# Moving the dense/sparse edge boundary from 428 to 492 tiles, and resizing the dense accumulator and the sparse ring to match

A Trainium2 kernel in raw Bass, reviewed for correctness before it was run.

## The reference

~~~python
import numpy as np
import jax
import jax.numpy as jnp
def _softmax(x, axis=-1):
    return jax.nn.softmax(x, axis=axis)
def _gelu(x):
    return jax.nn.gelu(x, approximate=True)
def _silu(x):
    return jax.nn.silu(x)
def _sigmoid(x):
    return jax.nn.sigmoid(x)
def _layernorm(x, axis=-1, eps=1e-05):
    m = jnp.mean(x, axis=axis, keepdims=True)
    v = jnp.var(x, axis=axis, keepdims=True)
    return (x - m) / jnp.sqrt(v + eps)
def _scatter_add(tgt, idx, src, axis=0):
    return tgt.at[idx].add(src)
def _segment_sum(src, seg, n):
    return jax.ops.segment_sum(src, seg, n)
kernel_name = 'mk_gnn_resnorm_d1_gnn_r8_4d5555'
def setup_inputs(seed: int=0):
    np.random.seed(seed)
    _w = jnp.asarray
    def _rec_inputs():
        import jax
        import jax.numpy as jnp
        _gk = jax.random.key(seed)
        x = -0.000202 + 1 * jax.random.normal(jax.random.fold_in(_gk, 1), (12500, 128), jnp.float32)
        src = jax.random.randint(jax.random.fold_in(_gk, 2), (200000,), 0, 12500, jnp.int32)
        dst = jnp.minimum((12500 * jax.random.uniform(jax.random.fold_in(_gk, 3), (200000,)) ** 2.0).astype(jnp.int32), 99999)
        _o = jnp.argsort(dst, stable=True)
        src = src[_o]
        dst = dst[_o]
        edge_type_9 = jax.random.randint(jax.random.fold_in(_gk, 12), (200000,), 0, 9, jnp.int32)
        return (x, src, dst, edge_type_9)
    x, src, dst, edge_type_9 = _rec_inputs()
    def _L0_gnn_setup():
        import jax, jax.numpy as jnp
        import numpy as np
        NUM_EDGE_TYPES = 8
        HIDDEN = 128
        N_NODES = 6250
        N_EDGES = 75000
        def _gru_cell(x, h, W_ih, W_hh, b_ih, b_hh):
            H = h.shape[-1]
            gi = x @ W_ih.T + b_ih
            gh = h @ W_hh.T + b_hh
            i_r, i_z, i_n = (gi[:, :H], gi[:, H:2 * H], gi[:, 2 * H:])
            h_r, h_z, h_n = (gh[:, :H], gh[:, H:2 * H], gh[:, 2 * H:])
            r = jax.nn.sigmoid(i_r + h_r)
            z = jax.nn.sigmoid(i_z + h_z)
            n = jnp.tanh(i_n + r * h_n)
            return (1.0 - z) * n + z * h
        key = jax.random.key(seed)
        ks = jax.random.split(key, 10)
        H = HIDDEN
        h = jax.random.normal(ks[0], (N_NODES, H), dtype=jnp.float32)
        edge_index = jax.random.randint(ks[1], (2, N_EDGES), 0, N_NODES, dtype=jnp.int32)
        edge_type = jax.random.randint(ks[2], (N_EDGES,), 0, NUM_EDGE_TYPES + 1, dtype=jnp.int32)
        s = 1.0 / np.sqrt(H)
        W_msg = jax.random.uniform(ks[3], (H, H), jnp.float32, -s, s)
        b_msg = jax.random.uniform(ks[4], (H,), jnp.float32, -s, s)
        edge_embed = jax.random.normal(ks[5], (NUM_EDGE_TYPES + 1, H), dtype=jnp.float32)
        W_ih = jax.random.uniform(ks[6], (3 * H, H), jnp.float32, -s, s)
        W_hh = jax.random.uniform(ks[7], (3 * H, H), jnp.float32, -s, s)
        b_ih = jax.random.uniform(ks[8], (3 * H,), jnp.float32, -s, s)
        b_hh = jax.random.uniform(ks[9], (3 * H,), jnp.float32, -s, s)
        return {'h': h, 'edge_index': edge_index, 'edge_type': edge_type, 'num_nodes': N_NODES, 'W_msg': W_msg, 'b_msg': b_msg, 'edge_embed': edge_embed, 'W_ih': W_ih, 'W_hh': W_hh, 'b_ih': b_ih, 'b_hh': b_hh}
    _L0_gnn_all = _L0_gnn_setup()
    _L0_gnn_in = {k: v for k, v in _L0_gnn_all.items() if k in ('W_msg', 'b_msg', 'edge_embed', 'W_ih', 'W_hh', 'b_ih', 'b_hh')}
    del _L0_gnn_all
    return {'x': x, 'src': src, 'dst': dst, 'edge_type_9': edge_type_9, 'L0_gnn_W_msg': _L0_gnn_in['W_msg'], 'L0_gnn_b_msg': _L0_gnn_in['b_msg'], 'L0_gnn_edge_embed': _L0_gnn_in['edge_embed'], 'L0_gnn_W_ih': _L0_gnn_in['W_ih'], 'L0_gnn_W_hh': _L0_gnn_in['W_hh'], 'L0_gnn_b_ih': _L0_gnn_in['b_ih'], 'L0_gnn_b_hh': _L0_gnn_in['b_hh']}
def reference(x, src, dst, edge_type_9, L0_gnn_W_msg, L0_gnn_b_msg, L0_gnn_edge_embed, L0_gnn_W_ih, L0_gnn_W_hh, L0_gnn_b_ih, L0_gnn_b_hh):
    import jax
    import jax.numpy as jnp
    def _L0_gnn_ref(h, edge_index, edge_type, num_nodes, W_msg, b_msg, edge_embed, W_ih, W_hh, b_ih, b_hh):
        import jax, jax.numpy as jnp
        import numpy as np
        NUM_EDGE_TYPES = 8
        HIDDEN = 128
        N_NODES = 6250
        N_EDGES = 75000
        def _gru_cell(x, h, W_ih, W_hh, b_ih, b_hh):
            H = h.shape[-1]
            gi = x @ W_ih.T + b_ih
            gh = h @ W_hh.T + b_hh
            i_r, i_z, i_n = (gi[:, :H], gi[:, H:2 * H], gi[:, 2 * H:])
            h_r, h_z, h_n = (gh[:, :H], gh[:, H:2 * H], gh[:, 2 * H:])
            r = jax.nn.sigmoid(i_r + h_r)
            z = jax.nn.sigmoid(i_z + h_z)
            n = jnp.tanh(i_n + r * h_n)
            return (1.0 - z) * n + z * h
        src = edge_index[0]
        dst = edge_index[1]
        src_h = h[src] @ W_msg.T + b_msg
        emb = edge_embed[jnp.clip(edge_type, 0, NUM_EDGE_TYPES)]
        msg = src_h + emb
        messages = jax.ops.segment_sum(msg, dst, num_segments=num_nodes)
        h_new = _gru_cell(messages, h[:num_nodes], W_ih, W_hh, b_ih, b_hh)
        result = jnp.zeros_like(h).at[:num_nodes].set(h_new)
        return result
    edge_index = jnp.stack([src, dst])
    x = _layernorm(x + _L0_gnn_ref(x, edge_index, edge_type_9, 12500, L0_gnn_W_msg, L0_gnn_b_msg, L0_gnn_edge_embed, L0_gnn_W_ih, L0_gnn_W_hh, L0_gnn_b_ih, L0_gnn_b_hh), axis=-1)
    return x
_drawn_inputs = setup_inputs
def setup_inputs(seed=0):
    import zlib
    import numpy as np
    out = dict(_drawn_inputs(seed))
    spreads = {}
    factors = {'L0_gnn_b_ih': 5.821, 'L0_gnn_b_hh': 7.52}
    for name, (base, spread) in spreads.items():
        noise = np.random.default_rng([zlib.crc32(name.encode()), seed]).standard_normal(out[name].shape)
        drawn = base * np.exp(spread * noise) if base else spread * noise
        out[name] = jnp.asarray(drawn.astype(out[name].dtype))
    for name, factor in factors.items():
        out[name] = (out[name] * factor).astype(out[name].dtype)
    return out
~~~

## The kernel before

This version passed the check below.

Parts that the change does not touch are left out, as marked.

~~~python
import math
import concourse.bass as bass
from concourse import mybir
from contextlib import ExitStack
N, H, E, NT = 12500, 128, 200000, 9
P = 128
G = 4
TILES = 1564
T0 = 428
NG = TILES - T0
GROUPS = NG // G
EP = TILES * P
W = 96
D = 15
NB = 3
DB = D // NB
HI = 98
TAIL = N - (HI - 1) * P
BC = DB * HI
RING = 34
KB = 3
ROUNDS = TILES // RING
GP = 384
DP = 512
BN = 256
LOW0 = 3 * BN
CB0 = 5
DCAP = BN * CB0
R = 16 * BN
NBLK = (N + BN - 1) // BN
ACC = N + 100
DUMP = N
EPS = 1e-5
MARGIN = 130.0
PARTS = 4
XC = 14
XH = HI // XC
LEAD = 5
REST = 14
AHEAD = 3
STEPS = (2, 3)
SHIFT = 3
DW = DCAP + D + 1
XS = 3 * HI * H // 2
F32 = mybir.dt.float32
BF16 = mybir.dt.bfloat16
F16 = mybir.dt.float16
I32 = mybir.dt.int32
U16 = mybir.dt.uint16
ALU = mybir.AluOpType
ACT = mybir.ActivationFunctionType
AX = mybir.AxisListType.X
ET = mybir.EngineType
def place(rank):
    return N * (rank / E) ** 2
def width(g):
    r = min(E, T0 * P + 512 * (g + 1))
    nodes = 512 * 2.0 * N * r / (E * E)
    return min(W, 4 * math.ceil((nodes + 7.0 * math.sqrt(512.0) * nodes / 512 + 4) / 4))
def dense_groups():
    out, t = [], 0
    while t < T0:
        best = 1
        for k in (2, 3, 4, 5, 6, 8, 12, 16):
            r = (t + k) * P
            per_node = E * E / (2.0 * N * r)
            if place(r) - place(t * P) + 5.5 * math.sqrt(P * k) / per_node + 1 <= D - 1:
                best = k
        best = min(best, T0 - t)
        out.append((t, best))
        t += best
    while len(out) % 4:
        i = max(range(len(out)), key=lambda j: out[j][1])
        t, k = out[i]
        out[i:i + 1] = [(t, k - k // 2), (t + k - k // 2, k // 2)]
    return out
DG = dense_groups()
QUADS = len(DG) // 4
def runs():
    out = []
    for j, (t, k) in enumerate(DG):
        if out and out[-1][2] == k:
            out[-1][3] += 1
        else:
            out.append([j, t, k, 1])
    return out
STAGES = ("hh", "ms", "ih", "rz", "t2", "th", "yt", "turn", "bn", "sd", "ln")
SLOTS = (("hh", "ms"), ("ih", "rz"), ("t2", "th", "zero"), ("yt",), ("turn",), ("bn", "sd"), ("ln",))
def dense_units():
    units = []
    for q in range(QUADS + 1):
        for s in range(4):
            if q < QUADS:
                t, k = DG[4 * q + s]
                units += [(0.75, ("B", 4 * q + s, e)) for e in range(t, t + k)]
            if q:
                units.append((2.2, ("F", q - 1, s)))
        if q:
            units.append((0.0, ("A", q - 1)))
    return units
def schedule():
    units = dense_units()
    total = sum(w for w, _ in units)
    items, lb, ub, low, clear = [], [], [], LOW0, LOW0 + 4 * BN
    blocks = list(range(CB0, NBLK))
    done, spent, active, late = 0, 0.0, [], None
    def step(more):
        nonlocal done, low, clear
        out = []
        for a in list(active):
            slot = a.pop(0)
            for it in slot:
                if it[0] == "zero":
                    clear = max(clear, BN * (it[2] + 1) + R)
            out += slot
            if not a:
                active.remove(a)
        if late is None:
            free = not active
        else:
            free = len(active) < 2 and (not active or len(SLOTS) - len(active[-1]) >= SHIFT - 1)
        if free and blocks:
            b = blocks[0]
            if b < CB0 or more:
                blocks.pop(0)
                slots = [[(s, done, b) for s in slot if s != "zero" or b >= CB0] for slot in SLOTS]
                if b >= CB0:
                    low = BN * (b + 1)
                    if b == CB0:
                        slots[0].insert(0, ("merge",))
                    elif (BN * b - LOW0) % R == 0:
                        slots[0].insert(0, ("wrap", b))
                done += 1
                active.append(slots)
        return out
    for g in range(GROUPS):
        lb.append(float(low))
        ub.append(float(clear - W))
        top = place(min(E, T0 * P + 512 * (g + 1)))
        assert top + MARGIN < clear - W
        chunks = [[("G", g)]]
        if g == 0:
            chunks.append([("dzero",)])
        if 2 * g <= XC:
            xi = [("X", c, k) for c, k in ((2 * g - 2, 1), (2 * g, 0), (2 * g - 1, 1), (2 * g + 1, 0))
                  if 0 <= c < XC]
            chunks += [[it] for it in xi]
        if 4 <= 4 + g < R // BN:
            chunks.append([("clear", 4 + g)])
            clear = LOW0 + BN * (5 + g)
        while units and g >= LEAD and spent <= total * (g - LEAD) / (GROUPS - REST - LEAD):
            w, u = units.pop(0)
            spent += w
            chunks.append([u])
        if not units and late is None and low > DCAP:
            late = done
            blocks = list(range(CB0)) + blocks
        n = STEPS[late is not None]
        for c in range(n):
            ready = blocks and (top - MARGIN >= BN * (blocks[0] + 1) or g == GROUPS - 1)
            chunks[(len(chunks) * c) // n].extend(step(ready))
        for c in chunks:
            items += c
    assert not units and late is not None
    while active or blocks:
        items += step(True)
    return items, lb, ub, late
ITEMS, LB, UB, LATE = schedule()
WG = [width(g) for g in range(GROUPS)]
ORDER = [it[2] for it in ITEMS if it[0] == "hh"]
def updates_before():
    n, out = 0, {}
    for it in ITEMS:
        out[it] = n
        n += {"G": 1, "A": 8, "zero": 1, "clear": 1, "dzero": 1, "merge": 2, "wrap": 2}.get(it[0], 0)
    return out
BEFORE = updates_before()
def wing(i, slow):
    return 0 if slow or i < LATE else (i - LATE + 1) % 2
def before(i, slow):
    j = i - 1
    while j >= 0 and wing(j, slow) != wing(i, slow):
        j -= 1
    return j + 1
def gnn_kernel(nc, x, xT, srcT, dstT, dstG, dstD, dstE, typT, low, wmT, bmsg, emb, wihT, whhT, bih, bhh, out):
    ctx = ExitStack()
    with ctx:
        def sb(name, shape, dt=F32):
            return ctx.enter_context(nc.sbuf_tensor(name, shape, dt))
        def pb(name, shape):
            return ctx.enter_context(nc.psum_tensor(name, shape, F32))
        def sem(name):
            return ctx.enter_context(nc.semaphore(name))
        mem = sb("mem", [P, XS + 2 * (R + W) + 2 * DW])
        xs = mem[:, 0:XS].bitcast(BF16).rearrange("p (c h f) -> p c h f", c=3, h=HI)
        ring = mem[:, XS:XS + 2 * (R + W)].rearrange("p (a n) -> p a n", a=2)
        den = mem[:, XS + 2 * (R + W):XS + 2 * (R + W) + 2 * DW].rearrange("p (a n) -> p a n", a=2)
        whole = mem[:, 0:2 * ACC].rearrange("p (a n) -> p a n", a=2)
        bbufs = sb("bbufs", [P, 2, HI * 4 * D], F16)
        Bb = [bbufs[:, k, :].rearrange("p (h d) -> p h d", h=HI) for k in range(2)]
        bbuf = bbufs[:, :, :].rearrange("p a n -> p (a n)").bitcast(F32)
        x1 = bbuf[:, HI * 2 * D:HI * 2 * D + 2 * XH * H].rearrange("p (c h f) -> p c h f", c=2, h=XH)
        gI = bbuf[:, 0:1536].bitcast(I32).rearrange("p (j e) -> p j e", j=3)
        dstI = bbuf[:, 1536:1536 + TILES].bitcast(I32)
        typI = bbuf[:, 3100:3100 + TILES].bitcast(I32)
        hiI = bbuf[:, 4664:4664 + T0].bitcast(I32)
        loI = bbuf[:, 5092:5092 + T0].bitcast(I32)
        idx = sb("idx", [P, TILES], I32)
        rel = sb("rel", [P, GROUPS, G], F16)
        key = sb("key", [P, T0], F16)
        lo = sb("lo", [P, T0], F16)
        dre = sb("dre", [P, T0], F16)
        typ = sb("typ", [P, TILES], F16)
        gbI = sb("gbI", [1, GROUPS], I32)
        dbI = sb("dbI", [1, len(DG)], I32)
        chk = bbuf[0:1, 5520:5520 + GROUPS]
        vi = sb("vi", [1, 8])
        flag = sb("flag", [1, 1], I32)
        dbase = sb("dbase", [P, len(DG)])
        dmax = sb("dmax", [1, len(DG)])
        iota = sb("iota", [P, D * HI], F16)
        iotaF = sb("iotaF", [P, W])
        ident = sb("ident", [P, P])
        xg = sb("xg", [P, RING, H])
        ohs = sb("ohs", [P, AHEAD, G * W])
        lbF = ohs[0:1, :, :].rearrange("p a w -> p (a w)")[:, 0:3 * GROUPS].rearrange("p (a g) -> p a g", a=3)
        tohb = sb("tohb", [P, AHEAD, G, NT], BF16)
        ohk = sb("ohk", [P, KB, D * HI], BF16)
        ohl = sb("ohl", [P, KB, P], BF16)
# ... lines 230 to 260 left out
        g_d = nc.dram_tensor("g_scratch", (2 * GP,), F32, kind="Internal").ap()
        d_d = nc.dram_tensor("d_scratch", (2 * DP,), F32, kind="Internal").ap()
# ... lines 263 to 274 left out
        S = {n: sem(n) for n in names}
# ... lines 276 to 358 left out
        def _(v):
# ... lines 360 to 396 left out
            for _ in range(2):
                link(v.tensor_scalar(chk, g0, float(LOW0 + R), float(R), ALU.is_ge, ALU.mult))
                link(v.tensor_tensor(g0, g0, chk, ALU.subtract))
            more(v.tensor_scalar(gbI[:, :], g0, float(LOW0), None, ALU.subtract))
            v.wait_ge(S["s_bd2"], 16)
            v.wait_ge(S["s_idx"], 16)
# ... lines 403 to 433 left out
            def final(kind, i, b, slow, seen):
# ... lines 435 to 438 left out
                yT = yTs[k]
                o = (n0 - LOW0) % R
                t = tns[k][:, :, 0:n]
                xx = xb[:, i % 2, 0:n]
# ... lines 443 to 479 left out
            with v.If(bad == 0):
# ... lines 481 to 514 left out
                def consume(it):
# ... lines 516 to 543 left out
                    elif it[0] == "merge":
                        v.wait_ge(S["s_acc"], seen)
                        m = den[:, :, LOW0:DCAP]
                        v.tensor_tensor(m, m, ring[:, :, 0:DCAP - LOW0], ALU.add).then_inc(S["s_acc"], 1)
                        v.wait_ge(S["s_acc"], seen + 1)
                        v.memset(ring[:, :, 0:DCAP - LOW0], 0.0).then_inc(S["s_acc"], 1)
                    elif it[0] == "wrap":
                        v.wait_ge(S["s_acc"], seen)
# ... lines 552 to 607 left out
        def _(pe):
            pe.wait_ge(S["s_fl"], 1)
            bad = read_flag(ET.PE)
            def final(kind, i, b, slow, seen):
# ... lines 612 to 617 left out
                if kind == "hh":
                    if slow:
                        pe.wait_ge(S["s_main"], 1)
                    else:
                        pe.wait_ge(S["s_acc"], seen)
                    o = (n0 - LOW0) % R
                    sums = whole[:, :, n0:n0 + n] if slow else \
                        den[:, :, n0:n0 + n] if b < CB0 else ring[:, :, o:o + n]
                    if p:
                        pe.wait_ge(S["s_ln"], p)
# ... lines 628 to 792 left out
def kernel(x, src, dst, edge_type_9, L0_gnn_W_msg, L0_gnn_b_msg, L0_gnn_edge_embed, L0_gnn_W_ih,
# ... lines 794 to 796 left out
    from concourse.bass_utils import run_bass_kernel_spmd
    cut = T0 * P
    def lay(a):
        return np.ascontiguousarray(a)
# ... lines 801 to 827 left out
    args = [nc.dram_tensor(f"in_{k}", a.shape, mybir.dt.from_np(a.dtype), kind="ExternalInput").ap()
            for k, a in arrays.items()]
    out = nc.dram_tensor("out_0", (N, H), F32, kind="ExternalOutput").ap()
# ... lines 831 to 834 left out
~~~

## The change

The change sends 64 more edge tiles of the low, high-degree nodes through the dense count-matrix path, so there are fewer sparse groups of gathers and one-hot products. The dense accumulator grows by one 256-node block (`CB0 = 6`, `LOW0 = 4 * BN`). The sparse ring gives up one block (`R = 15 * BN`), which keeps the large `mem` tensor at the same size. The schedule, group widths and dense groups are all rederived from these constants.

~~~diff
--- before.py
+++ after.py
@@ -5,9 +5,9 @@
 N, H, E, NT = 12500, 128, 200000, 9
 P = 128
 G = 4
 TILES = 1564
-T0 = 428
+T0 = 492
 NG = TILES - T0
 GROUPS = NG // G
 EP = TILES * P
 W = 96
@@ -22,12 +22,12 @@
 ROUNDS = TILES // RING
 GP = 384
 DP = 512
 BN = 256
-LOW0 = 3 * BN
-CB0 = 5
+LOW0 = 4 * BN
+CB0 = 6
 DCAP = BN * CB0
-R = 16 * BN
+R = 15 * BN
 NBLK = (N + BN - 1) // BN
 ACC = N + 100
 DUMP = N
 EPS = 1e-5
~~~

## The check

The check is the build for the chip, then a run in the instruction-level simulator with its race detector on. The run must end, and the outputs must be finite and agree with the reference within bounds. The ways it can end:

A. it passes
B. a data race: two accesses to the same memory (SBUF, PSUM or DRAM) that nothing orders, a PSUM bank conflict among them
C. a semaphore race: a wait that different increments can meet, or an increment or clear that is not ordered with a wait and can change what the wait sees
D. deadlock or hang: instructions wait on each other for ever, whether the build finds the cycle, the simulator stops, or the run times out
E. NaN or inf turns up in an output or on the way
F. wrong values: finite, but they differ from the reference by more than the check allows
G. a read of memory that was never written or still holds another tile's data, or an access out of bounds
H. the build refuses the kernel: no space, an operand or instruction that the hardware rules do not allow, or a check of the builder such as low-precision accumulation
I. the chip stops the program with an error

## The review, before the run

**Derived sizes.**
- `NG` = 1072, so `GROUPS` = 268 exactly, below `GP` = 384. `lbF` needs 804 of the 1152 words in `ohs`.
- `DCAP` = 1536 and `DW` = 1552. `mem` is 18816 + 7872 + 3104 = 29792 words, the same as before, and `whole` needs 25200.
- `dense_groups()` admits k = 2 only up to about tile 473, so the last tiles become single-tile groups. `len(DG)` rises from about 112 to about 152, below `DP`.

**Node ranges.**
- `place(492*128)` is about 1239, between `LOW0` = 1024 and `DCAP` = 1536, with more than `MARGIN` on both sides.
- The first sparse groups land at ring offset 215 or more. The merge still covers two blocks (`DCAP - LOW0` = 512).

**Ring laps.**
- Laps end at 4864, 8704 and 12544. The two passes of `for _ in range(2):` suffice, since 12544 > 12500.
- Wraps fall at blocks 19 and 34. No 256-node block straddles the ring end, and the last one ends at offset 3796.
- `clear` items run for g = 0 to 10 and reach `LOW0 + R`.

**Schedule.**
- At g = 0, 1260 + 130 < 2048 - 96. Afterwards `clear` stays about a thousand nodes or more ahead.
- Units drain by g = 254 with `low > DCAP`, so both asserts hold. `BEFORE` is regenerated from `ITEMS`, so `s_acc` targets move with the items. No hang is visible.

**Merge.** The read of `ring` and the following `memset` are separated by `v.wait_ge(S["s_acc"], seen + 1)`. This also shows that the kernel orders same-engine reuse by semaphore. The Trainium skill (VectorE: DVE Perf Modes) warns that the Vector engine's drain does not make a same-engine read-after-write safe.

**Setup scratch in `bbuf`: the place that deserves the least trust.** These views have literal starts but T0-dependent lengths:
- `hiI = bbuf[:, 4664:4664 + T0]`
- `loI = bbuf[:, 5092:5092 + T0]`
- `chk = bbuf[0:1, 5520:5520 + GROUPS]`

With T0 = 428 they tile exactly: 4664+428 = 5092 and 5092+428 = 5520. With T0 = 492:
- `hiI` covers 4664–5156.
- `loI` covers 5092–5584.
- `chk` covers 5520–5788.

So `hiI` and `loI` share 64 words on every partition. The high parts of tiles 428–491 sit on the low parts of tiles 0–63. `loI` also lands on the first 64 words of `chk` on partition 0. The diff changes none of these offsets.

The `chk` overlap is probably harmless. Its visible uses go through `link`, and the next operation, `more(v.tensor_scalar(gbI[:, :], g0, ...))`, reads `g0`.

The `hiI`/`loI` pair is different. By their names and neighbours they are the two independent halves of the source index, feeding `key` and `lo`. Two separate buffers suggest that both are written before either is converted.

`link` appears to increment and then wait, because `g0 - chk` follows `chk` directly. `more` appears to increment without waiting. Independent operations would naturally be issued through `more`, so the two writes, or one write and the other's conversion, would touch the same bytes with no wait between. That was legal while the ranges were disjoint and is a race now.

If every step happens to be linked, one array overwrites part of the other. About 8192 edges then get wrong one-hot columns and the values are wrong. It is harmless only if `hiI` is fully consumed, with a wait, before `loI` is written. The omitted lines leave this open.

**Space.** `key`, `lo` and `dre` grow by 384 bytes together, and the three dense-group arrays by roughly 480. `rel` and `gbI` shrink by about 190. The visible tensors come to about 196 KB per partition. The Trainium skill (SBUF — State Buffer) gives about 208 KiB usable, and other tensors are not shown, so an allocation refusal is possible.

**Numerics.** No dtype changes. Key values stay below `D*HI` = 1470, which is exact in F16.

Chances: A 8%, B 55%, C 1%, D 2%, E 1%, F 19%, G 2%, H 11%, I 1%.

Forecast: B

## The result

The version failed with a data race.

~~~text
RaceCondition: Single-core race (core 0)
WRITE(bbufs) without proper synchronization with prior op WRITE(bbufs) which is DVE instruction #42, but this WRITE is only synchronized with DVE instructions through #22.
Prior Instruction I-6597 : DVE TensorScalarPtr out=[dt.int32@bbufs_set+4664:[[5880, 128], [1, 492]]] in=[dt.int32@idx_set+1072:[[1564, 128], [1, 492]], 7] op0=AluOpType.arith_shift_right reverse0=False op1=AluOpType.bypass reverse1=False apply_transpose=False is_tensor_scalar_addr=False is_scalar_tensor_tensor=False is_tensor_tensor_scan=False negate_second_output=False  update:S[s_d]++1
Current Instruction I-6598 : DVE TensorScalarPtr out=[dt.int32@bbufs_set+5092:[[5880, 128], [1, 492]]] in=[dt.int32@idx_set+1072:[[1564, 128], [1, 492]], 127] op0=AluOpType.bitwise_and reverse0=False op1=AluOpType.bypass reverse1=False apply_transpose=False is_tensor_scalar_addr=False is_scalar_tensor_tensor=False is_tensor_tensor_scan=False negate_second_output=False  update:S[s_d]++1
~~~

## The repair

A later version passed the same check. Against the failing version:

~~~diff
--- before.py
+++ after.py
@@ -198,28 +198,28 @@
         whole = mem[:, 0:2 * ACC].rearrange("p (a n) -> p a n", a=2)
         bbufs = sb("bbufs", [P, 2, HI * 4 * D], F16)
         Bb = [bbufs[:, k, :].rearrange("p (h d) -> p h d", h=HI) for k in range(2)]
         bbuf = bbufs[:, :, :].rearrange("p a n -> p (a n)").bitcast(F32)
         x1 = bbuf[:, HI * 2 * D:HI * 2 * D + 2 * XH * H].rearrange("p (c h f) -> p c h f", c=2, h=XH)
         gI = bbuf[:, 0:1536].bitcast(I32).rearrange("p (j e) -> p j e", j=3)
         dstI = bbuf[:, 1536:1536 + TILES].bitcast(I32)
         typI = bbuf[:, 3100:3100 + TILES].bitcast(I32)
         hiI = bbuf[:, 4664:4664 + T0].bitcast(I32)
-        loI = bbuf[:, 5092:5092 + T0].bitcast(I32)
+        loI = bbuf[:, 4664 + T0:4664 + 2 * T0].bitcast(I32)
         idx = sb("idx", [P, TILES], I32)
         rel = sb("rel", [P, GROUPS, G], F16)
         key = sb("key", [P, T0], F16)
         lo = sb("lo", [P, T0], F16)
         dre = sb("dre", [P, T0], F16)
         typ = sb("typ", [P, TILES], F16)
         gbI = sb("gbI", [1, GROUPS], I32)
         dbI = sb("dbI", [1, len(DG)], I32)
-        chk = bbuf[0:1, 5520:5520 + GROUPS]
+        chk = bbuf[0:1, 0:GROUPS]
         vi = sb("vi", [1, 8])
         flag = sb("flag", [1, 1], I32)
         dbase = sb("dbase", [P, len(DG)])
         dmax = sb("dmax", [1, len(DG)])
         iota = sb("iota", [P, D * HI], F16)
         iotaF = sb("iotaF", [P, W])
         ident = sb("ident", [P, P])
         xg = sb("xg", [P, RING, H])
         ohs = sb("ohs", [P, AHEAD, G * W])
~~~

## Which parts matter

Each of these was run through the same check:

- only the part of the repair at lines 207 to 207 (from `loI = bbuf[:, 5092:5092 + T0].bitcast(I32)`) of the failing version: passed the check
- only the part of the repair at lines 216 to 216 (from `chk = bbuf[0:1, 5520:5520 + GROUPS]`) of the failing version: failed with a data race, as before

## Why

**The fault.** Two scratch views in `bbuf` start at literal offsets, while their lengths follow `T0`:

- `hiI = bbuf[:, 4664:4664 + T0].bitcast(I32)`
- `loI = bbuf[:, 5092:5092 + T0].bitcast(I32)`

At T0 = 428 the layout was exact. `hiI` ended at 4664 + 428 = 5092, where `loI` began, and `loI` ended at 5520, where `chk` began. At T0 = 492, `hiI` covers words 4664 to 5155 and `loI` covers 5092 to 5583. The last 64 columns of `hiI` (428 to 491) are then the first 64 columns of `loI`, on all 128 partitions. The change raised `T0` and left these starts alone.

**How the message arises.** The prior instruction writes 492 int32 words at `bbufs_set+4664`, shifting the `idx` columns from 1072 on right by 7. The current instruction writes 492 words at `bbufs_set+5092`, masking the same columns with 127. Both run on the Vector engine, and each only increments `s_d`.

The second write is ordered with that engine through instruction #22, but the first write is instruction #42. No wait between the two covers #42. Before the change their outputs were disjoint, so none was needed. Now they share bytes and the detector reports write against write.

**The repair.** The decisive line is `loI = bbuf[:, 4664 + T0:4664 + 2 * T0].bitcast(I32)`. `loI` now starts at 5156, where `hiI` ends, and finishes at 5648, inside the 5880 words of a partition. Applied alone, this line passed. It is a cure: the two arrays no longer share bytes, and the start now follows `T0`.

The line `chk = bbuf[0:1, 0:GROUPS]` is not needed for this check. Applied alone, it failed with the same kind of race, because `hiI` and `loI` still overlap.

With only the `loI` line applied, `chk` still covers 5520 to 5787 and so shares 128 words of partition 0 with `loI`. That version passed, so the existing order was enough for that overlap. The full repair instead puts `chk` on the first 268 words of `gI`, and that also passed. The statements that order `chk` against its neighbours are partly among the omitted lines, so the exact reason is not settled.

**A wait in place of the move.** Ordering the second write after the first would remove the reported pair (not run). It would still let `loI` overwrite 64 columns of `hiI`, unless `hiI` had been consumed first. The two instructions carry consecutive numbers on one engine, which leaves no room between them for a Vector conversion of `hiI`. Such a wait would therefore probably turn the race into wrong values.

**Not settled.** The readers of `hiI` and `loI` are not printed, so what the damaged columns do to the output was not observed.

## On a chip

Very probably yes: the two arrays share 64 words per partition, so in either landing order one of them is damaged, covering 64 × 128 = 8192 edge slots, and the outputs would be wrong unless `hiI` were read before `loI` is written. This rests on the printed offsets and the consecutive instruction numbers; how the chip orders two such writes is not shown, although the Trainium skill's VectorE page (VectorE: DVE Perf Modes) warns that the engine's drain does not make a same-engine read-after-write safe.

## The review in hindsight

The review forecast B and named the exact pair. The deciding step was to put numbers on every view with a literal start and a `T0`-dependent length: "So `hiI` and `loI` share 64 words on every partition." It then asked whether anything separates the two writes. It read `more` as incrementing without waiting and judged it likely that both writes would be issued that way, while leaving open that every step was linked. The message bears out the missing wait: both instructions only increment `s_d`, and the second is ordered only through #22 while the first is #42.

Its judgement that the `chk` overlap was "probably harmless" also held as far as was run. Moving `loI` alone passed, although `loI` and `chk` then share 128 words of partition 0.

The open doubt about space (H at 11%) is answered too, since the repaired version builds and passes with the same T0 = 492. The review has no real flaw.

## What to carry to other kernels

When a size constant changes, list every hand-placed view of a shared scratch buffer and recompute start and end with the new number; a literal start beside a length that follows the constant is the pattern to look for. Ranges that tile exactly under the old value deserve special care, because any growth of a range whose neighbour has a literal start runs into that neighbour. Two writes on the Vector engine that were legal with neither a wait nor an explicit drain between them while disjoint become a race once they share bytes. Deriving a start from the previous view's end, as the passing repair did for `loI`, removes the overlap between those two views, while a wait alone would leave the arrays sharing storage.
